# A change to a kernel

A Trainium2 kernel in Tile for eight cores. Each change is traced through the code before it is run; then its result is given, and at the end why.

## The inputs

From the reference program:

~~~python
kernel_name = 'mk_seq_postln_d1_jaxref_r8_26aad3'
_drawn_inputs = setup_float32
def setup_float32(seed: int=0):
    np.random.seed(seed)
    _w = jnp.asarray
    def _L0_attn_setup():
        import jax, jax.numpy as jnp
        import numpy as np
        import math
        NUM_HEADS = 8
        D_HEAD = 128
        DEPTH = 1
        LAMBDA_INIT = 0.8 - 0.6 * math.exp(-0.3 * DEPTH)
        EPS = 1e-05
        key = jax.random.key(0)
        ks = jax.random.split(key, 10)
        B, N, D = (2, 256, 128)
        s = 0.02
        return {'X': jax.random.normal(ks[0], (B, N, D), jnp.float32), 'Wq': jax.random.normal(ks[1], (2 * D_HEAD * NUM_HEADS, D), jnp.float32) * s, 'Wk': jax.random.normal(ks[2], (2 * D_HEAD * NUM_HEADS, D), jnp.float32) * s, 'Wv': jax.random.normal(ks[3], (2 * D_HEAD * NUM_HEADS, D), jnp.float32) * s, 'Wo': jax.random.normal(ks[4], (D, 2 * D_HEAD * NUM_HEADS), jnp.float32) * s, 'lambda_q1': jax.random.normal(ks[5], (NUM_HEADS, D_HEAD), jnp.float32) * 0.1, 'lambda_k1': jax.random.normal(ks[6], (NUM_HEADS, D_HEAD), jnp.float32) * 0.1, 'lambda_q2': jax.random.normal(ks[7], (NUM_HEADS, D_HEAD), jnp.float32) * 0.1, 'lambda_k2': jax.random.normal(ks[8], (NUM_HEADS, D_HEAD), jnp.float32) * 0.1, 'rms_scale': jnp.ones((2 * D_HEAD,), jnp.float32)}
    _L0_attn_in = _L0_attn_setup()
    def _L0_ffn_setup():
        import jax, jax.numpy as jnp
        import numpy as np
        NUM_EXPERTS = 8
        EXPERT_CAPACITY = 2.0
        key = jax.random.key(0)
        k1, k2, k3, k4 = jax.random.split(key, 4)
        B, T, C, H, E = (4, 512, 128, 512, NUM_EXPERTS)
        x = jax.random.normal(k1, (B, T, C), jnp.float32)
        gate_w = jax.random.normal(k2, (C, E), jnp.float32) * 0.02
        w1 = jax.random.normal(k3, (E, C, H), jnp.float32) * 0.02
        w2 = jax.random.normal(k4, (E, H, C), jnp.float32) * 0.02
        return {'x': x, 'gate_w': gate_w, 'w1': w1, 'w2': w2}
    _L0_ffn_in = _L0_ffn_setup()
    _d = {'L0_attn_X': _L0_attn_in['X'], 'L0_attn_Wq': _L0_attn_in['Wq'], 'L0_attn_Wk': _L0_attn_in['Wk'], 'L0_attn_Wv': _L0_attn_in['Wv'], 'L0_attn_Wo': _L0_attn_in['Wo'], 'L0_attn_lambda_q1': _L0_attn_in['lambda_q1'], 'L0_attn_lambda_k1': _L0_attn_in['lambda_k1'], 'L0_attn_lambda_q2': _L0_attn_in['lambda_q2'], 'L0_attn_lambda_k2': _L0_attn_in['lambda_k2'], 'L0_attn_rms_scale': _L0_attn_in['rms_scale'], 'L0_ffn_gate_w': _L0_ffn_in['gate_w'], 'L0_ffn_w1': _L0_ffn_in['w1'], 'L0_ffn_w2': _L0_ffn_in['w2']}
    _x0 = _d['L0_attn_X']
    _d['L0_attn_X'] = jax.random.normal(jax.random.fold_in(jax.random.key(0), 1), (2, 1024, 128), dtype=_x0.dtype)
    del _x0
    return _d
def setup_float32(seed=0):
    import zlib
    import numpy as np
    out = dict(_drawn_inputs(seed))
    spreads = {'L0_attn_rms_scale': (1.0, 0.2)}
    factors = {'L0_attn_lambda_k2': 3.025, 'L0_ffn_gate_w': 5.373, 'L0_ffn_w1': 4.805, 'L0_ffn_w2': 4.739}
    for name, (base, spread) in spreads.items():
        noise = np.random.default_rng([zlib.crc32(name.encode()), seed]).standard_normal(out[name].shape)
        drawn = base * np.exp(spread * noise) if base else spread * noise
        out[name] = jnp.asarray(drawn.astype(out[name].dtype))
    for name, factor in factors.items():
        out[name] = (out[name] * factor).astype(out[name].dtype)
    return out
def setup_inputs():
    return {k: jnp.asarray(v).astype(jnp.bfloat16) for k, v in setup_float32(0).items()}
~~~

## The kernel

This version passes the check below.

~~~python
import math
import concourse.bass as bass
from concourse import mybir
from concourse.libnrt import PhysicalAddress, get_dma_mask_from_physical, logical_to_physical_core_id
from concourse.masks import make_identity
F32 = mybir.dt.float32
F16 = mybir.dt.float16
BF = mybir.dt.bfloat16
ALU = mybir.AluOpType
ACTF = mybir.ActivationFunctionType
ENG = mybir.EngineType
LAMBDA_INIT = 0.8 - 0.6 * math.exp(-0.3)
SCALE = 1.0 / math.sqrt(128.0)
EPS = 1e-5
GROUP = [list(range(8))]
ROUNDS = 4
CAND = 32
S_MIN = 1.0
S_MAX = 32768.0
def input_shard_spec():
    return {"L0_attn_X": ("core_a", None, None)}
def kernel(tc, ins, outs):
    nc = tc.nc
    with tc.manual_schedule(engines={ENG.PE, ENG.Activation, ENG.DVE, ENG.Pool, ENG.SP}):
        kernel_body(tc, nc, ins, outs)
def kernel_body(tc, nc, ins, outs):
    X = ins["L0_attn_X"]
    out = outs[0]
    with tc.sbuf_pool(name="cst", bufs=1) as cst, tc.sbuf_pool(
        name="work", bufs=3
    ) as work, tc.psum_pool(name="pM", bufs=1) as pM:
        wqo = cst.tile([128, 2, 128], BF, name="wqo")
        wko = cst.tile([128, 2, 128], BF, name="wko")
        wvo = cst.tile([128, 2, 128], BF, name="wvo")
        woo = cst.tile([128, 128, 2], BF, name="woo")
        wq0 = cst.tile([128, 2, 128], BF, name="wq0")
        wk0 = cst.tile([128, 2, 128], BF, name="wk0")
        xk = cst.tile([128, 8, 128], BF, name="xk")
        w1 = cst.tile([128, 8, 512], BF, name="w1")
        w2 = cst.tile([128, 8, 4, 128], BF, name="w2")
        gw = cst.tile([128, 8], BF, name="gw")
        gs = cst.tile([128, 2], BF, name="gs")
        lam4 = cst.tile([8, 4, 128], BF, name="lam4")
        Wq, Wk, Wv, Wo = (ins["L0_attn_W" + c] for c in "qkvo")
        pairs = "(p j) d -> p j d"
        z = cst.tile([128, 2, 128], F32, name="z")
        warm = cst.tile([128, 512], BF, name="warm")
        idb = cst.tile([128, 128], BF, name="idb")
        nc.scalar.dma_start(out=xk[:], in_=X[0].rearrange("(p t) d -> p t d", t=8))
        pid_sp = nc.sync.partition_id()
        hrow = bass.ds(pid_sp * 256, 256)
        nc.scalar.dma_start(out=wq0[:], in_=Wq[0:256, :].rearrange(pairs, j=2))
        nc.scalar.dma_start(out=wk0[:], in_=Wk[0:256, :].rearrange(pairs, j=2))
        nc.vector.memset(warm[:], 0.0)
        make_identity(nc, idb[:])
        nc.scalar.preload_act_table_set("natural_log_exp_and_others")
        nc.sync.dma_start(out=wqo[:], in_=Wq[hrow, :].rearrange(pairs, j=2))
        nc.sync.dma_start(out=wko[:], in_=Wk[hrow, :].rearrange(pairs, j=2))
        nc.sync.dma_start(out=gw[:], in_=ins["L0_ffn_gate_w"][:, :])
        nc.sync.dma_start(out=gs[:], in_=ins["L0_attn_rms_scale"].rearrange("(p j) -> p j", j=2))
        nc.sync.dma_start(out=woo[:], in_=Wo[:, hrow].rearrange("d (p j) -> d p j", j=2))
        nc.sync.dma_start(out=wvo[:], in_=Wv[hrow, :].rearrange(pairs, j=2))
        for i, n in enumerate(("lambda_q1", "lambda_k1", "lambda_q2", "lambda_k2")):
            nc.sync.dma_start(out=lam4[:, i], in_=ins["L0_attn_" + n][:, :])
        idf = cst.tile([128, 128], F32, name="idf")
        idh = cst.tile([128, 136], F16, name="idh")
        onesf = cst.tile([128, 128], F32, name="onesf")
        onesb = cst.tile([128, 128], BF, name="onesb")
        onesh = cst.tile([128, 128], F16, name="onesh")
        mhalf = cst.tile([128, 2], F32, name="mhalf")
        epst = cst.tile([128, 1], F32, name="epst")
        xk1 = cst.tile([128, 8, 130], BF, name="xk1")
        nc.vector.memset(onesb[:], 1.0)
        nc.vector.memset(onesf[:], 1.0)
        nc.vector.memset(onesh[:], 1.0)
        nc.vector.memset(mhalf[:], -0.5)
        nc.vector.memset(epst[:], EPS)
        nc.vector.memset(xk1[:, :, 128:130], 1.0)
        ci = cst.tile([128, CAND], mybir.dt.int32, name="ci")
        cand = cst.tile([128, ROUNDS, CAND], F32, name="cand")
        step = cst.tile([128, ROUNDS, CAND], F32, name="step")
        nc.vector.tensor_copy(idf[:], idb[:])
        nc.vector.tensor_copy(idh[:, 0:128], idb[:])
        nc.gpsimd.tensor_copy(xk1[:, 0:4, 0:128], xk[:, 0:4])
        nc.gpsimd.tensor_copy(xk1[:, 4:8, 0:128], xk[:, 4:8])
        allo = cst.tile([128, 2, 2, 4, 128], BF, name="allo")
        xoT = cst.tile([128, 256], BF, name="xoT")
        xT = cst.tile([128, 8, 128], BF, name="xT")
        M0 = cst.tile([128, 256], F16, name="M0")
        ownM = cst.tile([128, 256], F16, name="ownM")
        ownG = cst.tile([128, 264], F16, name="ownG")
        allM = cst.tile([128, 8, 256], F16, name="allM")
        allG = cst.tile([128, 8, 264], F16, name="allG")
        QT = cst.tile([128, 8, 512], F16, name="QT")
        nlam = cst.tile([128, 8], F32, name="nlam")
        acc = cst.tile([128, 2, 136], F32, name="acc")
        gsf = cst.tile([128, 2], F32, name="gsf")
        gwc = cst.tile([128, 8], F32, name="gwc")
        gwl = cst.tile([128, 8], F16, name="gwl")
        woT = cst.tile([128, 2, 136], F16, name="woT")
        rall = cst.tile([128, 8, 2, 2], F32, name="rall")
        okc = cst.tile([128, 1], F32, name="okc")
        flag = cst.tile([1, 1], mybir.dt.int32, name="flag")
        pid = nc.vector.partition_id()
        pid_pool = nc.gpsimd.partition_id()
        own_x = xk[:].rearrange("p (j c) d -> p j c d", j=2)[:, :, bass.ds(pid % 4, 1)].rearrange("p j o d -> p j (o d)")
        x1 = cst.tile([128, 2, 128], F32, name="x1")
        x1b = cst.tile([128, 2, 128], BF, name="x1b")
        x1lo = cst.tile([128, 2, 128], BF, name="x1lo")
        x1T = cst.tile([128, 256], BF, name="x1T")
        p = cst.tile([128, 2, 8], F32, name="p")
        pall = cst.tile([128, 8, 16], F32, name="pall")
        tall = cst.tile([128, 8, 2], F32, name="tall")
        wm = cst.tile([128, 2, 8], F32, name="wm")
        st = cst.tile([128, 2, 6], F32, name="st")
        mv = cst.tile([128, 2, 2], F32, name="mv")
        rstd = cst.tile([128, 2], F32, name="rstd")
        fin = cst.tile([128, 2, 128], BF, name="fin")
        def rstd_of(j):
            nc.scalar.activation(rstd[:, j : j + 1], mv[:, j, 1:2], ACTF.Ln, bias=epst[:])
            nc.scalar.activation(rstd[:, j : j + 1], rstd[:, j : j + 1], ACTF.Exp, scale=-0.5)
        mxn = cst.tile([128, 2], F32, name="mxn")
        gd = cst.tile([128, 2, 8], F32, name="gd")
        se = cst.tile([128, 2], F32, name="se")
        pe = cst.tile([128, 2, 8], F32, name="pe")
        def gate_max(j):
            nc.vector.tensor_reduce(mxn[:, j : j + 1], acc[:, j, 128:136], axis=mybir.AxisListType.X, op=ALU.max)
        def gate_sub(j):
            nc.vector.tensor_scalar(gd[:, j], acc[:, j, 128:136], mxn[:, j : j + 1], None, op0=ALU.subtract)
        def gate_exp(j):
            nc.scalar.activation(
                pe[:, j], gd[:, j], ACTF.Exp, scale=rstd[:, j : j + 1], accum_out=se[:, j : j + 1]
            )
        def x1b_of(j):
            nc.vector.tensor_scalar(
                x1b[:, j], acc[:, j, 0:128], mv[:, j, 0:1], rstd[:, j : j + 1], op0=ALU.subtract, op1=ALU.mult
            )
        def x1T_of(j, t):
            nc.tensor.transpose(t[:], x1b[:, j], idb[:])
            nc.vector.tensor_copy(x1T[:, j * 128 : j * 128 + 128], t[:])
        def gate_p(j):
            nc.vector.reciprocal(se[:, j : j + 1], se[:, j : j + 1])
            nc.vector.tensor_scalar(p[:, j], pe[:, j], se[:, j : j + 1], None, op0=ALU.mult)
        ve = cst.tile([128, 1], F32, name="ve")
        gt = cst.tile([128, 8], F32, name="gt")
        gq = cst.tile([128, 8], F32, name="gq")
        def gate_half(j):
            nc.vector.tensor_scalar(
                gd[:, j], acc[:, j, 128:136], mxn[:, j : j + 1], 0.5, op0=ALU.subtract, op1=ALU.mult
            )
        def rstd_pool(j):
            nc.vector.tensor_scalar(ve[:], mv[:, j, 1:2], EPS, None, op0=ALU.add)
            nc.gpsimd.tensor_tensor(rstd[:, j : j + 1], ve[:], mhalf[:, 0:1], op=ALU.pow)
        def gate_tanh(j):
            nc.scalar.activation(gt[:], gd[:, j], ACTF.Tanh, scale=rstd[:, j : j + 1])
            nc.vector.tensor_scalar(gq[:], gt[:], -1.0, 1.0, op0=ALU.mult, op1=ALU.add)
            nc.vector.reciprocal(gq[:], gq[:])
            nc.vector.scalar_tensor_tensor(
                out=pe[:, j], in0=gt[:], scalar=1.0, in1=gq[:], op0=ALU.add, op1=ALU.mult, accum_out=se[:, j : j + 1]
            )
        EARLY = 8
        SOON = (1, 2, 3, 4, 0, 5)
        hps = {}
        hts = {}
        def f1_mm(e, j, half=None):
            if (e, j) not in hps:
                pool, tag = (pM, "mB") if (e, j) == (0, 0) else (py, "Y") if j == 0 and 4 <= e < 7 else (ph, "h")
                hps[e, j] = pool.tile([128, 4, 128], F32, tag=tag, name="h")
            for k in range(4) if half is None else (2 * half, 2 * half + 1):
                nc.tensor.matmul(
                    hps[e, j][:, k], lhsT=w1[:, e, bass.ds(k, 128, 4)], rhs=x1T[:, j * 128 : j * 128 + 128],
                    start=True, stop=True,
                )
        def f1_gelu(e, j):
            hts[e, j] = work.tile([128, 4, 128], BF, tag="hT", bufs=16, name="hT")
            nc.scalar.activation(hts[e, j][:], hps[e, j][:], ACTF.Gelu)
        def norm(rs, lam, us, js, P):
            t1 = {}
            for j in js:
                nc.vector.reciprocal(rs[:, j], us[j][:, :, 128])
            for j in js:
                t1[j] = work.tile([128, 128], F32, tag="t1%d" % j, name="t1")
                nc.vector.tensor_scalar(
                    t1[j][:], us[j][:, 1, 0:128], rs[:, j, 1:2], lam, op0=ALU.mult, op1=ALU.mult
                )
            for j in js:
                nc.vector.scalar_tensor_tensor(
                    out=P[:, j], in0=us[j][:, 0, 0:128], scalar=rs[:, j, 0:1], in1=t1[j][:],
                    op0=ALU.mult, op1=ALU.add,
                )
        def fmisc(shape, dt):
            v = hps[2, 0][:].rearrange("p k n -> p (k n)").bitcast(dt)
            if len(shape) == 2:
                return v[:, 0 : shape[1]]
            return v[:, 0 : shape[1] * shape[2]].rearrange("p (a b) -> p a b", a=shape[1])
        def safe_attention(x1p):
            with tc.sbuf_pool(name="fb", bufs=1) as fb:
                nc.scalar.preload_act_table_set("natural_log_exp_and_others")
                xTf = fb.tile([128, 8, 128], F32, name="xTf")
                xoTf = fb.tile([128, 256], F32, name="xoTf")
                nc.vector.tensor_copy(xTf[:], xT[:])
                nc.vector.tensor_copy(xoTf[:], xoT[:])
                nc.vector.tensor_copy(acc[:, :, 0:128], own_x)
                t = fmisc([128, 2, 8], F32)
                for j in range(2):
                    nc.tensor.matmul(
                        t[:, j], lhsT=xoTf[:, j * 128 : j * 128 + 128], rhs=gwc[:], start=True, stop=True
                    )
                nc.vector.tensor_copy(acc[:, :, 128:136], t[:])
                with tc.For_i(0, 8, 1) as h:
                    rows = bass.ds(h * 256, 256)
                    wq = fb.tile([128, 2, 128], BF, tag="wq", name="wq")
                    wk = fb.tile([128, 2, 128], BF, tag="wk", name="wk")
                    nc.sync.dma_start(out=wq[:], in_=Wq[rows, :].rearrange("(m p) d -> p m d", m=2))
                    nc.sync.dma_start(out=wk[:], in_=Wk[rows, :].rearrange("(m p) d -> p m d", m=2))
                    us = fb.tile([128, 2, 2, 129], F32, tag="us", name="us")
                    with tc.For_i(0, 2, 1) as m:
                        wqm = fb.tile([128, 128], BF, tag="wqm", name="wqm")
                        wkm = fb.tile([128, 128], BF, tag="wkm", name="wkm")
                        nc.vector.tensor_copy(wqm[:], wq[:, bass.ds(m, 1)].rearrange("p o d -> p (o d)"))
                        nc.vector.tensor_copy(wkm[:], wk[:, bass.ds(m, 1)].rearrange("p o d -> p (o d)"))
                        Mf = fb.tile([128, 128], F32, tag="Mf", name="Mf")
                        Qf = fb.tile([128, 128], F32, tag="Qf", name="Qf")
                        t = fmisc([128, 128], F32)
                        nc.tensor.matmul(t[:], lhsT=wqm[:], rhs=wkm[:], start=True, stop=True)
                        nc.vector.tensor_copy(Mf[:], t[:])
                        with tc.For_i(0, 2, 1) as j:
                            xj = fb.tile([128, 128], F32, tag="xj", name="xj")
                            nc.vector.tensor_copy(xj[:], xoTf[:, bass.ds(j * 128, 128)])
                            t = fmisc([128, 128], F32)
                            nc.tensor.matmul(t[:], lhsT=Mf[:], rhs=xj[:], start=True, stop=True)
                            nc.vector.tensor_copy(Qf[:], t[:])
                            s = [hps[k, 0][:].rearrange("p k n -> p (k n)") for k in (0, 3)]
                            for k in range(2):
                                nc.tensor.matmul(
                                    s[k], lhsT=Qf[:],
                                    rhs=xTf[:, 4 * k : 4 * k + 4].rearrange("p t q -> p (t q)"), start=True, stop=True,
                                )
                            mx2 = fb.tile([128, 2], F32, tag="mx2", name="mx2")
                            mx = fb.tile([128, 1], F32, tag="mx", name="mx")
                            e = fb.tile([128, 8, 128], F16, tag="e", name="fe")
                            eT = fb.tile([128, 8, 128], F16, tag="eT", name="feT")
                            for k in range(2):
                                nc.vector.tensor_reduce(mx2[:, k : k + 1], s[k], axis=mybir.AxisListType.X, op=ALU.max)
                            nc.vector.tensor_reduce(mx[:], mx2[:], axis=mybir.AxisListType.X, op=ALU.max)
                            nc.vector.tensor_scalar(mx[:], mx[:], -SCALE, None, op0=ALU.mult)
                            for k in range(2):
                                nc.scalar.activation(
                                    e[:, 4 * k : 4 * k + 4].rearrange("p t q -> p (t q)"), s[k], ACTF.Exp, scale=SCALE,
                                    bias=mx[:],
                                )
                            t = fmisc([128, 8, 128], F16)
                            for k in range(8):
                                nc.tensor.transpose(t[:, k], e[:, k], idh[:, 0:128])
                            nc.vector.tensor_copy(eT[:], t[:])
                            u = fmisc([128, 129], F32)
                            for k in range(8):
                                nc.tensor.matmul(
                                    u[:], lhsT=eT[:, k], rhs=xk1[:, k, 0:129], start=(k == 0), stop=(k == 7)
                                )
                            nc.vector.tensor_copy(us[:, bass.ds(j, 1), bass.ds(m, 1)].rearrange("p o m f -> p (o m f)"), u[:])
                    P = fb.tile([128, 2, 128], F16, tag="P", name="fP")
                    PT = fb.tile([128, 2, 128], F16, tag="PT", name="fPT")
                    ss = fb.tile([128, 2], F32, tag="ss", name="fss")
                    junk = fb.tile([128, 128], F32, tag="junk", name="fjunk")
                    rs = fb.tile([128, 2, 2], F32, tag="rs", name="frs")
                    lam = fb.tile([128, 1], F32, tag="lam", name="flam")
                    nc.vector.tensor_copy(lam[:], nlam[:, bass.ds(h, 1)])
                    norm(rs, lam[:], [us[:, j] for j in range(2)], (0, 1), P)
                    t = fmisc([128, 2, 128], F16)
                    for j in range(2):
                        nc.tensor.transpose(t[:, j], P[:, j], idh[:, 0:128])
                    nc.vector.tensor_copy(PT[:], t[:])
                    for j in range(2):
                        gn = fmisc([128, 264], F32)
                        nc.tensor.matmul(
                            gn[:], lhsT=PT[:, j], rhs=allG[:, bass.ds(h, 1)].rearrange("p o f -> p (o f)"),
                            start=True, stop=True,
                        )
                        nc.vector.tensor_tensor_reduce(
                            out=junk[:], in0=gn[:, 0:128], in1=P[:, j], scale=1.0 / 256, scalar=EPS,
                            op0=ALU.mult, op1=ALU.add, accum_out=ss[:, j : j + 1],
                        )
                        nc.scalar.activation(ss[:, j : j + 1], ss[:, j : j + 1], ACTF.Ln)
                        nc.scalar.activation(ss[:, j : j + 1], ss[:, j : j + 1], ACTF.Exp, scale=-0.5)
                        nc.vector.scalar_tensor_tensor(
                            out=acc[:, j], in0=gn[:, 128:264], scalar=ss[:, j : j + 1], in1=acc[:, j],
                            op0=ALU.mult, op1=ALU.add,
                        )
                for j in range(2):
                    nc.vector.bn_stats(st[:, j], acc[:, j, 0:128])
                    nc.vector.bn_aggr(mv[:, j], st[:, j])
                for j in range(2):
                    gate_max(j)
                    gate_sub(j)
                    rstd_of(j)
                    x1b_of(j)
                    gate_exp(j)
                    gate_p(j)
                    if j:
                        nc.tensor.transpose(x1p[:], x1b[:, j], idb[:])
                    else:
                        x1T_of(j, fmisc([128, 128], BF))
                nc.scalar.preload_act_table_set("gelu_and_others")
                for e in SOON:
                    for k in range(4):
                        nc.tensor.matmul(
                            hps[2, 0][:, k], lhsT=w1[:, e, bass.ds(k, 128, 4)], rhs=x1T[:, 0:128], start=True, stop=True
                        )
                    nc.scalar.activation(hts[e, 0][:], hps[2, 0][:], ACTF.Gelu)
                for e in range(EARLY):
                    if e not in SOON:
                        f1_mm(e, 0)
        def misc(shape, dt, tag="mA", name="misc"):
            return pM.tile(shape, dt, tag=tag, name=name)
        with tc.psum_pool(name="pS", bufs=3) as pS, tc.psum_pool(name="pU", bufs=3) as pU:
            def heat(n, cols=512):
                t = pU.tile([128, 512], F32, tag="U", name="heat") if cols == 256 else misc([128, 512], F32, "mA")
                for _ in range(n):
                    nc.tensor.matmul(t[:, 0:cols], lhsT=warm[:, 0:128], rhs=warm[:, 0:cols], start=True, stop=True)
            def maps(dst, wq, wk, ts):
                for j in range(2):
                    for m in range(2):
                        nc.tensor.matmul(
                            ts[m][:], lhsT=wq[m * 64 : m * 64 + 64, j], rhs=wk[m * 64 : m * 64 + 64, j],
                            start=(j == 0), stop=(j == 1),
                        )
                nc.scalar.copy(dst[:, 0:128], ts[0][:])
                nc.vector.tensor_copy(dst[:, 128:256], ts[1][:])
            def own_maps():
                maps(ownM, wqo, wko, [pU.tile([128, 128], F32, tag="U", name="pmap") for _ in range(2)])
            def own_gate():
                nc.vector.tensor_copy(gsf[:], gs[:])
                t = misc([128, 8], F32, tag="mB", name="pgm")
                nc.tensor.matmul(t[:], lhsT=onesb[:], rhs=gw[:], start=True, stop=True)
                nc.vector.scalar_tensor_tensor(
                    out=gwc[:], in0=t[:], scalar=-1.0 / 128, in1=gw[:], op0=ALU.mult, op1=ALU.add
                )
                nc.vector.tensor_copy(idh[:, 128:136], gwc[:])
            def own_wo():
                t = misc([128, 2, 136], F32, tag="mA", name="pwo")
                for j in range(2):
                    nc.tensor.matmul(t[:, j], lhsT=woo[:, :, j], rhs=idh[:], start=True, stop=True)
                for j in range(2):
                    nc.vector.tensor_scalar(
                        woT[:, j], t[:, j], gsf[:, j : j + 1], 1.0 - LAMBDA_INIT, op0=ALU.mult, op1=ALU.mult
                    )
            def own_gn():
                t = misc([128, 264], F32, tag="mB", name="pgn")
                for j in range(2):
                    nc.tensor.matmul(t[:, 0:128], lhsT=wvo[:, j], rhs=wvo[:, j], start=(j == 0), stop=(j == 1))
                for j in range(2):
                    nc.tensor.matmul(t[:, 128:264], lhsT=wvo[:, j], rhs=woT[:, j], start=(j == 0), stop=(j == 1))
                nc.vector.tensor_copy(ownG[:], t[:])
            pid_pe = nc.tensor.partition_id()
            heat(7, 256)
            tq = pS.tile([128, 2, 128], BF, tag="S", name="pxo")
            for j in range(2):
                nc.tensor.transpose(
                    tq[:, j], xk[:, bass.ds(pid_pe % 4 + 4 * j, 1), :].rearrange("p o d -> p (o d)"), idb[:]
                )
            nc.vector.tensor_copy(xoT[:], tq[:].rearrange("p j q -> p (j q)"))
            tk = [pS.tile([128, 4, 128], BF, tag="S", name="pxk") for _ in range(2)]
            def keys(k0):
                for k in (k0, k0 + 1):
                    nc.tensor.transpose(tk[k0 // 4][:, k % 4], xk[:, k], idb[:])
            keys(0)
            nc.scalar.copy(xT[:, 0:2], tk[0][:, 0:2])
            maps(M0, wq0, wk0, [misc([128, 128], F32, tag=tag, name="pmap") for tag in ("mA", "mB")])
            own_maps()
            def emit_q(h, src):
                if h == 0:
                    for m, eng in ((0, nc.vector.tensor_copy), (1, nc.scalar.copy)):
                        t = misc([128, 256], F32, tag="mA" if m == 0 else "mB", name="pq0")
                        nc.tensor.matmul(
                            t[:], lhsT=src[:, m * 128 : m * 128 + 128], rhs=xoT[:], start=True, stop=True
                        )
                        eng(QT[:, h, m * 256 : m * 256 + 256], t[:])
                    return
                t = pS.tile([128, 512], F32, tag="S", name="pq")
                for m in range(2):
                    nc.tensor.matmul(
                        t[:, m * 256 : m * 256 + 256], lhsT=src[:, m * 128 : m * 128 + 128], rhs=xoT[:],
                        start=True, stop=True,
                    )
                nc.vector.tensor_copy(QT[:, h], t[:])
            emit_q(0, M0)
            keys(2)
            nc.scalar.copy(xT[:, 2:4], tk[0][:, 2:4])
            keys(4)
            keys(6)
            nc.vector.tensor_copy(xT[:, 4:8], tk[1][:])
            ls = cst.tile([8, 2], F32, name="ls")
            le = cst.tile([8, 2], F32, name="le")
            def lam_a():
                pr = work.tile([8, 128], F32, name="pr")
                for i in range(2):
                    nc.vector.tensor_tensor_reduce(
                        out=pr[:], in0=lam4[:, 2 * i], in1=lam4[:, 2 * i + 1], scale=1.0, scalar=0.0,
                        op0=ALU.mult, op1=ALU.add, accum_out=ls[:, i : i + 1],
                    )
                nc.scalar.activation(le[:], ls[:], ACTF.Exp)
                nc.vector.tensor_tensor(gwl[:], gwc[:], idh[:, 128:136], op=ALU.subtract)
            def lam_b():
                nl8 = cst.tile([8, 1], F32, name="nl8")
                nc.vector.scalar_tensor_tensor(
                    out=nl8[:], in0=le[:, 1:2], scalar=-LAMBDA_INIT, in1=le[:, 0:1], op0=ALU.add, op1=ALU.subtract
                )
                dl = cst.tile([8, 8], F32, name="dl")
                nc.vector.tensor_scalar(dl[:], idf[0:8, 0:8], nl8[:], None, op0=ALU.mult)
                return dl
            def lam_c(dl):
                t = misc([128, 3, 8], F32, name="plam")
                nc.tensor.matmul(t[:, 0], lhsT=onesf[0:8, :], rhs=dl[:], start=True, stop=True)
                for j in range(2):
                    for k, g in enumerate((idh[:, 128:136], gwl[:])):
                        nc.tensor.matmul(
                            t[:, 1 + j], lhsT=xoT[:, j * 128 : j * 128 + 128], rhs=g, start=(k == 0), stop=(k == 1),
                        )
                nc.vector.tensor_copy(nlam[:], t[:, 0])
                nc.vector.tensor_copy(acc[:, :, 128:136], t[:, 1:3])
                nc.vector.tensor_copy(acc[:, :, 0:128], own_x)
            U = {}
            E = {}
            PP = {}
            def unit_of(i):
                j, r = divmod(i - 8, 28)
                return 1 + r // 4, j, r % 4
            def qk(i):
                s = pS.tile([128, 512], F32, tag="S", name="S")
                if i < 8:
                    nc.tensor.matmul(s[:], lhsT=xT[:, i], rhs=QT[:, 0], start=True, stop=True)
                else:
                    h, j, u = unit_of(i)
                    qv = QT[:, h].rearrange("p (m j q) -> p m j q", m=2, j=2)[:, :, j]
                    for k in range(2):
                        nc.tensor.matmul(
                            s[:, k * 256 : k * 256 + 256].rearrange("p (m q) -> p m q", m=2),
                            lhsT=xT[:, 2 * u + k], rhs=qv, start=True, stop=True,
                        )
                e = work.tile([128, 4, 128], F16, tag="E", bufs=8, name="E")
                nc.scalar.activation(e[:].rearrange("p a q -> p (a q)"), s[:], ACTF.Exp, scale=SCALE)
                E[i] = e
            def pv(i):
                if i < 8:
                    h, u = 0, i
                    todo = [(j, m, i, m * 2 + j) for j in range(2) for m in range(2)]
                else:
                    h, j, u = unit_of(i)
                    todo = [(j, m, 2 * u + k, k * 2 + m) for k in range(2) for m in range(2)]
                if u == 0:
                    for j in sorted({x[0] for x in todo}):
                        U[h, j] = pU.tile([128, 2, 129], F32, tag="U", name="U")
                e = E.pop(i)
                for j, m, k, a in todo:
                    nc.tensor.matmul(
                        U[h, j][:, m], lhsT=e[:, a], rhs=xk1[:, k, 0:129],
                        start=(k == 0 and m == 0), stop=(k == 7 and m == 1), skip_group_check=True,
                    )
            def u_norm(h, j):
                P = work.tile([128, 2, 128], F16, tag="P", name="P")
                norm(rall[:, h], nlam[:, h : h + 1], {j: U[h, j][:]}, (j,), P)
                PP[h, j] = [P[:, j]]
            def u_t(h, j, tag="mA", eng=nc.scalar.copy):
                tp = (py if tag == "Y" else pM).tile([128, 128], F16, tag=tag, name="tp")
                nc.tensor.transpose(tp[:], PP[h, j][0], idh[:, 0:128])
                PT = work.tile([128, 128], F16, tag="PT", name="PT")
                eng(PT[:], tp[:])
                PP[h, j].append(PT)
            def u_gn(h, j, tag="mB"):
                if (h, j) in ((0, 1), (5, 1)):
                    gn = pU.tile([128, 264], F32, tag="U", name="gn")
                elif tag == "Y":
                    gn = py.tile([128, 264], F32, tag="Y", name="gn")
                else:
                    gn = misc([128, 264], F32, tag=tag, name="gn")
                nc.tensor.matmul(gn[:], lhsT=PP[h, j][1][:], rhs=allG[:, h], start=True, stop=True)
                PP[h, j].append(gn)
            def u_ss(h, j, eng="pool"):
                eng = "act" if (h, j) == (5, 1) else eng
                P, PT, gn = PP[h, j]
                ss = work.tile([128, 1], F32, tag="ss", name="ss")
                junk = work.tile([128, 128], F32, tag="junk", name="junk")
                nc.vector.tensor_tensor_reduce(
                    out=junk[:], in0=gn[:, 0:128], in1=P, scale=1.0 / 256, scalar=EPS,
                    op0=ALU.mult, op1=ALU.add, accum_out=ss[:],
                )
                PP[h, j].append(ss)
                if eng == "pool":
                    u_r(h, j, eng)
            def u_r(h, j, eng="act"):
                ss = PP[h, j].pop()
                r = work.tile([128, 1], F32, tag="r", name="r")
                if eng == "pool":
                    nc.gpsimd.tensor_tensor(r[:], ss[:], mhalf[:, 0:1], op=ALU.pow)
                else:
                    nc.scalar.activation(r[:], ss[:], ACTF.Ln)
                    nc.scalar.activation(r[:], r[:], ACTF.Exp, scale=-0.5)
                PP[h, j].append(r)
            def u_acc(h, j):
                P, PT, gn, r = PP[h, j]
                nc.vector.scalar_tensor_tensor(
                    out=acc[:, j], in0=gn[:, 128:264], scalar=r[:], in1=acc[:, j], op0=ALU.mult, op1=ALU.add,
                )
            UNITS = [(0, 0), (0, 1)] + [(h, j) for j in range(2) for h in range(1, 8)]
            STAGES = {}
            def at(i, f, k):
                STAGES.setdefault(i, []).append((f, UNITS[k]))
            for k in range(16):
                e = 4 * k + 6
                n, t, g, a = e, e + 5, e + 7, e + 9
                if k < 2:
                    n, t, g, a = ((12, 14, 16, 19), (14, 18, 20, 22))[k]
                if k == 13:
                    t, g, a = 61, 63, 99
                for slot, fs in ((n, (u_norm,)), (t, (u_t,)), (g, (u_gn, u_ss)), (a, (u_acc,))):
                    if slot < 64:
                        for f in fs:
                            at(slot, f, k)
            NT = 64
            LAG = 3
            for i in range(NT):
                qk(i)
                if i == 1:
                    own_gate()
                if i == 2:
                    own_wo()
                if i == 4:
                    own_gn()
                    with tc.collective(replica_groups=GROUP, shared_outs=[allM[:], allG[:]], sems=2) as cc:
                        rm, rg = cc.sems
                        cc.remote_dma_broadcast_einops(allM[:], ownM[:], remote_sem=rm, repeat="R p f -> S p R f")
                        cc.remote_dma_broadcast_einops(allG[:], ownG[:], remote_sem=rg, repeat="R p f -> S p R f")
                        cc.wait_inc(rm, 16, acquire=[allM[:]])
                        cc.wait_inc(rg, 16, acquire=[allG[:]])
                    nc.gpsimd.iota(ci[:], [[1, CAND]], base=1, channel_multiplier=0)
                    for r in range(ROUNDS):
                        nc.gpsimd.tensor_scalar(cand[:, r], ci[:], float(CAND) ** -(r + 1), None, op0=ALU.mult)
                        nc.gpsimd.memset(step[:, r], float(CAND) ** -(r + 1))
                    nc.gpsimd.memset(allo[:], 0.0)
                if i == 7:
                    lam_a()
                if i == 9:
                    dl = lam_b()
                if i == 11:
                    lam_c(dl)
                if i >= LAG:
                    pv(i - LAG)
                for f, (h, j) in STAGES.get(i, ()):
                    f(h, j)
                if i == 5:
                    emit_q(1, allM[:, 1])
                if i >= 9 and i % 4 == 1 and i < 33:
                    emit_q((i - 1) // 4, allM[:, (i - 1) // 4])
                if i == 48:
                    nc.vector.bn_stats(st[:, 0], acc[:, 0, 0:128])
                    gate_max(0)
                if i == 49:
                    nc.vector.bn_aggr(mv[:, 0], st[:, 0])
                    gate_sub(0)
                if i == 50:
                    rstd_of(0)
                if i == 51:
                    x1b_of(0)
                    gate_exp(0)
                if i == 53:
                    x1T_of(0, misc([128, 128], BF, tag="mA", name="x1p"))
                    gate_p(0)
                if i % 4 < 2 and i >= 36:
                    for _ in range(3):
                        nc.vector.memset(z[0:1, 0, 0:1], 0.0)
                if i == 12:
                    nc.vector.memset(w1[0:1, 0, 0:1], 0.0)
                    nc.vector.memset(w2[0:1, 0, 0, 0:1], 0.0)
                    nc.sync.dma_start(out=w1[:], in_=ins["L0_ffn_w1"].rearrange("e c h -> c e h"))
                    nc.sync.dma_start(out=w2[:], in_=ins["L0_ffn_w2"].rearrange("e (p k) c -> p e k c", k=4))
            pv(NT - 3)
            pv(NT - 2)
            pv(NT - 1)
            u_t(6, 1)
            nc.scalar.preload_act_table_set("gelu_and_others")
            u_r(5, 1, "pool")
            u_norm(7, 1)
            u_gn(6, 1)
        with tc.psum_pool(name="ph", bufs=3, reuse_waits="tile") as ph, tc.psum_pool(
            name="py", bufs=3, reuse_waits="tile"
        ) as py:
            f1_mm(1, 0)
            u_t(7, 1, "Y")
            f1_gelu(1, 0)
            u_ss(6, 1, "act")
            u_r(6, 1, "pool")
            u_acc(5, 1)
            f1_mm(2, 0)
            f1_gelu(2, 0)
            f1_mm(3, 0)
            f1_gelu(3, 0)
            u_gn(7, 1, "Y")
            f1_mm(4, 0)
            f1_gelu(4, 0)
            okr = work.tile([128, 32], F32, name="okr")
            rv = rall[:].rearrange("p h j m -> p (h j m)")
            nc.vector.tensor_scalar(okr[:], rv, 1.0 / S_MAX, None, op0=ALU.is_ge)
            nc.vector.scalar_tensor_tensor(
                out=okr[:], in0=rv, scalar=1.0 / S_MIN, in1=okr[:], op0=ALU.is_le, op1=ALU.mult, accum_out=okc[:]
            )
            okp = misc([1, 1], F32, tag="mA", name="okp")
            nc.tensor.matmul(okp[:], lhsT=okc[:], rhs=onesf[:, 0:1], start=True, stop=True)
            u_ss(7, 1, "act")
            u_r(7, 1, "pool")
            u_acc(6, 1)
            nc.vector.tensor_scalar(flag[:], okp[:], 128 * 32 - 0.5, None, op0=ALU.is_lt)
            u_acc(7, 1)
            f1_mm(0, 0)
            f1_gelu(0, 0)
            nc.vector.bn_stats(st[:, 1], acc[:, 1, 0:128])
            nc.vector.bn_aggr(mv[:, 1], st[:, 1])
            rstd_pool(1)
            gate_max(1)
            gate_half(1)
            unsafe = nc.values_load(flag[0:1, 0:1], min_val=0, max_val=1)
            f1_mm(5, 0)
            f1_gelu(5, 0)
            f1_mm(6, 0)
            f1_mm(7, 0)
            heat(3)
            x1b_of(1)
            gate_tanh(1)
            gate_p(1)
            x1p = misc([128, 128], BF, tag="mA", name="x1p")
            nc.tensor.transpose(x1p[:], x1b[:, 1], idb[:])
            with tc.If(unsafe > 0, preferred_fallthrough_block=True):
                safe_attention(x1p)
            nc.vector.tensor_copy(x1T[:, 128:256], x1p[:])
            with tc.collective(replica_groups=GROUP, shared_outs=[pall[:]], sems=1) as cc:
                (recv,) = cc.sems
                cc.remote_dma_broadcast_einops(
                    pall[:], p[:].rearrange("p j e -> p (j e)"), remote_sem=recv, repeat="R p f -> S p R f"
                )
                cc.wait_inc(recv, 16, acquire=[pall[:]])
            Y, YT = {}, {}
            TILES = (
                (((0, 0), (1, 0), (2, 0)), "Y"),
                (((3, 0), (4, 0)), "Y"),
                (((5, 0), (6, 0), (7, 0), (0, 1)), "Y"),
                (((1, 1), (2, 1), (3, 1), (4, 1)), "h"),
                (((5, 1), (6, 1), (7, 1)), "h"),
            )
            def f2(e, j, half):
                if (e, j) not in Y:
                    es, tag = next((es, tag) for es, tag in TILES if (e, j) in es)
                    pool = py if tag == "Y" else ph
                    t = pool.tile([128, len(es), 128], F32, tag=tag, name="Y")
                    for k, x in enumerate(es):
                        YT[x] = t[:, k:]
                        Y[x] = t[:, k]
                y = Y[e, j]
                for k in (2 * half, 2 * half + 1):
                    nc.tensor.matmul(y, lhsT=hts[e, j][:, k], rhs=w2[:, e, k], start=(k == 0), stop=(k == 3))
            resid = {}
            base = {}
            kks = {}
            cmps = {}
            later = {}
            def probs(b, i):
                return pall[:].rearrange("p r (j e) -> p (r j) e", j=2)[:, 8 * b : 8 * b + 8, bass.ds(i, 1)]
            def search_cmp(r, b):
                cmp = cmps[b] = work.tile([128, 8, CAND], F16, tag="cmp%d" % b, name="cmp")
                cd = cand[:, r].unsqueeze(1).to_broadcast([128, 8, CAND])
                if r < 2:
                    v = probs(b, pid).to_broadcast([128, 8, CAND])
                else:
                    v = resid[b][:].unsqueeze(2).to_broadcast([128, 8, CAND])
                if r == 0:
                    nc.vector.tensor_tensor(cmp[:], v, cd, op=ALU.is_ge)
                    return
                k = kks[b]
                o = 1 - b
                if o in later:
                    ro, ko = later.pop(o)
                    new = work.tile([128, 8], F32, tag="resid%d" % o, name="resid")
                    old = probs(o, pid).rearrange("p k o -> p (k o)") if ro == 1 else resid[o][:]
                    nc.vector.tensor_scalar(new[:], old, ko[:], None, op0=ALU.subtract)
                    resid[o] = new
                nc.vector.scalar_tensor_tensor(
                    out=cmp[:], in0=v, scalar=k[:], in1=cd, op0=ALU.subtract, op1=ALU.is_ge
                )
                if r + 1 < ROUNDS:
                    later[b] = (r, k)
                if r == 1:
                    base[b] = k
                else:
                    ks = work.tile([128, 1], F32, tag="ks%d" % b, name="ks")
                    nc.gpsimd.tensor_tensor(ks[:], k[:], base[b][:], op=ALU.add)
                    base[b] = ks
            def search_cnt(r, b):
                cmp = cmps[b]
                cnt = misc([128, CAND], F32, "m" + "AB"[b])[:]
                for k in range(8):
                    nc.tensor.matmul(cnt, lhsT=onesh[:], rhs=cmp[:, k], start=(k == 0), stop=(k == 7))
                kk = kks[b] = work.tile([128, 1], F32, tag="kk%d" % b, bufs=ROUNDS, name="kk")
                cj = work.tile([128, CAND], F32, tag="cj", name="cj")
                nc.vector.scalar_tensor_tensor(
                    out=cj[:], in0=cnt, scalar=255.5, in1=step[:, r], op0=ALU.is_ge, op1=ALU.mult, accum_out=kk[:]
                )
                if r + 1 == ROUNDS:
                    nc.vector.tensor_tensor(thr2[:, b : b + 1], kk[:], base[b][:], op=ALU.add)
            thr2 = cst.tile([128, 2], F32, name="thr2")
            def thresholds():
                with tc.collective(replica_groups=GROUP, shared_outs=[tall[:]], sems=1) as cc:
                    (recv,) = cc.sems
                    cc.remote_dma_broadcast_einops(tall[:], thr2[:], remote_sem=recv, repeat="R p f -> S p R f")
                    cc.wait_inc(recv, 16, acquire=[tall[:]])
            def weights():
                tv = tall[:, :, bass.ds(pid // 4, 1)].rearrange("p e o -> p o e").to_broadcast([128, 2, 8])
                nc.vector.tensor_tensor(wm[:], p[:], tv, op=ALU.is_ge)
                nc.vector.tensor_tensor(wm[:], wm[:], p[:], op=ALU.mult)
            st2 = work.tile([128, 2, 6], F32, tag="st", name="st2")
            mv2 = work.tile([128, 2, 2], F32, tag="mv", name="mv2")
            rstd2 = work.tile([128, 2], F32, name="rstd2")
            zp, YW, begun = {}, {}, set()
            def weigh(j, es, eng):
                if j not in zp:
                    zp[j] = misc([128, 128], F32, "m" + "AB"[j])
                yw = work.tile([128, len(es), 128], BF, tag="yw", bufs=6, name="yw")
                for k, e in enumerate(es):
                    YW[e, j] = yw[:, k]
                if eng == "act":
                    for k, e in enumerate(es):
                        nc.scalar.activation(yw[:, k], Y[e, j], ACTF.Copy, scale=wm[:, j, e : e + 1])
                else:
                    nc.vector.tensor_tensor(
                        yw[:], YT[es[0], j][:, 0 : len(es)],
                        wm[:, j, es[0] : es[0] + len(es)].unsqueeze(2).to_broadcast([128, len(es), 128]), op=ALU.mult,
                    )
            def add_up(j, terms, last=False):
                for i, t in enumerate(terms):
                    nc.tensor.matmul(
                        zp[j][:], lhsT=idb[:], rhs=t, start=(j not in begun),
                        stop=(last and i == len(terms) - 1), skip_group_check=True,
                    )
                    begun.add(j)
            def ln_stats(j):
                nc.vector.bn_stats(st2[:, j], zp[j][:])
                nc.vector.bn_aggr(mv2[:, j], st2[:, j])
            def ln_rstd(j):
                nc.scalar.activation(
                    rstd2[:, j : j + 1], mv2[:, j, 1:2], ACTF.Abs_reciprocal_sqrt, bias=epst[:]
                )
            def ln_out(j):
                nc.vector.tensor_scalar(
                    fin[:, j], zp[j][:], mv2[:, j, 0:1], rstd2[:, j : j + 1], op0=ALU.subtract, op1=ALU.mult
                )
            for j in range(2):
                nc.gpsimd.tensor_scalar(
                    x1[:, j], acc[:, j, 0:128], mv[:, j, 0:1], rstd[:, j : j + 1], op0=ALU.subtract, op1=ALU.mult
                )
                nc.gpsimd.tensor_tensor(x1lo[:, j], x1[:, j], x1b[:, j], op=ALU.subtract)
            search_cmp(0, 0)
            search_cmp(0, 1)
            for e in range(EARLY):
                if e not in SOON:
                    f1_gelu(e, 0)
            n1, n2, n3 = 2 * EARLY, 0, 0
            for c in "yyyyyyyyyyyyffcffycffycffycffycffycffycffycyyyyyyyyyyyyy":
                if c == "f":
                    f1_mm(n1 // 2 % 8, n1 // 16, n1 % 2)
                    if n1 % 2:
                        f1_gelu(n1 // 2 % 8, n1 // 16)
                    n1 += 1
                elif c == "c":
                    r, b = divmod(n3, 2)
                    search_cnt(r, b)
                    n3 += 1
                    if r + 1 < ROUNDS:
                        search_cmp(r + 1, b)
                    if n3 == 2 * ROUNDS:
                        thresholds()
                elif c == "y":
                    j, e = divmod(n2 // 2, 8)
                    f2(e, j, n2 % 2)
                    n2 += 1
            nc.scalar.preload_act_table_set("abs_reciprocal_sqrt_and_small")
            weights()
            weigh(0, (0, 1, 2), "dve")
            weigh(0, (5, 6, 7), "act")
            weigh(0, (3, 4), "dve")
            weigh(1, (0,), "act")
            weigh(1, (1, 2), "dve")
            for j in range(2):
                add_up(j, (x1b[:, j], x1lo[:, j]))
            add_up(0, [YW[e, 0] for e in (0, 1, 2, 3, 4, 5, 6, 7)], True)
            nc.vector.bn_stats(st2[:, 0], zp[0][:])
            weigh(1, (3, 4), "dve")
            weigh(1, (5, 6, 7), "act")
            add_up(1, [YW[e, 1] for e in range(8)], True)
            nc.vector.bn_aggr(mv2[:, 0], st2[:, 0])
            ln_rstd(0)
            nc.vector.bn_stats(st2[:, 1], zp[1][:])
            ln_out(0)
            nc.vector.bn_aggr(mv2[:, 1], st2[:, 1])
            ln_rstd(1)
            ln_out(1)
        parts = [(j, slice(0, 128)) for j in range(2)]
        with tc.collective(replica_groups=GROUP, shared_outs=[allo[:]], sems=len(parts)) as cc:
            for arm in tc.SwitchCoreId([ENG.Pool]):
                rank = arm.logical % 8
                chip = [
                    PhysicalAddress.from_phys(
                        logical_to_physical_core_id(arm.logical - rank + r, arm.node_id_4), node_id=arm.node_id_4
                    )
                    for r in range(8)
                ]
                masks = [get_dma_mask_from_physical(c.phys, chip[0].phys) for c in chip]
                for (j, part), sem in zip(parts, cc.sems):
                    cc.remote_dma(
                        allo[part, rank // 4, j, rank % 4], fin[part, j], remote_sem=sem, pid=chip[0].pnc,
                        routing_id=chip[0].rid, dma_engine_mask=masks[rank],
                    )
                if rank == 0:
                    for (j, part), sem in zip(parts, cc.sems):
                        cc.wait_inc(sem, sum(bin(m).count("1") for m in masks), acquire=[allo[part, :, j]])
        rows = out.rearrange("b (p j c) d -> p b j (c d)", j=2, c=4)
        for i, (j, part) in enumerate(parts):
            eng = nc.scalar if i % 2 else nc.sync
            eng.dma_start(out=rows[part, :, j], in_=allo[part, :, j].rearrange("p b c d -> p b (c d)"))
~~~

## The check

Each version is built for the chip and then run in the instruction-level simulator with its race detector on. The run must end, and the outputs must be finite and agree with the reference within bounds. A version can fail by a data race, a semaphore race, a deadlock, NaN or inf, wrong values, a read of memory that it has not written, or a refusal by the build. The simulator fills memory that was never written with NaN and refuses most reads of bytes that still belong to an earlier tile. Tile gives a tile its slot at its first write; tiles of one tag take their slots in the order in which the code first writes them, while other ready work may be reordered; a deadlock over slots is found when the kernel is built.

## Change 1, to the kernel above

~~~diff
--- before.py
+++ after.py
@@ -79,6 +79,8 @@
         ci = cst.tile([128, CAND], mybir.dt.int32, name="ci")
         cand = cst.tile([128, ROUNDS, CAND], F32, name="cand")
         step = cst.tile([128, ROUNDS, CAND], F32, name="step")
+        candl = cst.tile([128, CAND + 1], F32, name="candl")
+        stepl = [cst.tile([128, CAND + 1], F32, name="stepl%d" % b) for b in range(2)]
         nc.vector.tensor_copy(idf[:], idb[:])
         nc.vector.tensor_copy(idh[:, 0:128], idb[:])
         nc.gpsimd.tensor_copy(xk1[:, 0:4, 0:128], xk[:, 0:4])
@@ -537,6 +539,10 @@
                     for r in range(ROUNDS):
                         nc.gpsimd.tensor_scalar(cand[:, r], ci[:], float(CAND) ** -(r + 1), None, op0=ALU.mult)
                         nc.gpsimd.memset(step[:, r], float(CAND) ** -(r + 1))
+                    nc.gpsimd.memset(candl[:, CAND:], -4.0)
+                    nc.gpsimd.tensor_copy(candl[:, 0:CAND], cand[:, ROUNDS - 1])
+                    for t in stepl:
+                        nc.gpsimd.memset(t[:], float(CAND) ** -ROUNDS)
                     nc.gpsimd.memset(allo[:], 0.0)
                 if i == 7:
                     lam_a()
@@ -665,12 +671,13 @@
             def probs(b, i):
                 return pall[:].rearrange("p r (j e) -> p (r j) e", j=2)[:, 8 * b : 8 * b + 8, bass.ds(i, 1)]
             def search_cmp(r, b):
-                cmp = cmps[b] = work.tile([128, 8, CAND], F16, tag="cmp%d" % b, name="cmp")
-                cd = cand[:, r].unsqueeze(1).to_broadcast([128, 8, CAND])
+                n = CAND + (r + 1 == ROUNDS)
+                cmp = cmps[b] = work.tile([128, 8, n], F16, tag="cmp%d%d" % (b, n), name="cmp")
+                cd = (cand[:, r] if n == CAND else candl[:]).unsqueeze(1).to_broadcast([128, 8, n])
                 if r < 2:
-                    v = probs(b, pid).to_broadcast([128, 8, CAND])
+                    v = probs(b, pid).to_broadcast([128, 8, n])
                 else:
-                    v = resid[b][:].unsqueeze(2).to_broadcast([128, 8, CAND])
+                    v = resid[b][:].unsqueeze(2).to_broadcast([128, 8, n])
                 if r == 0:
                     nc.vector.tensor_tensor(cmp[:], v, cd, op=ALU.is_ge)
                     return
@@ -690,21 +697,22 @@
                 if r == 1:
                     base[b] = k
                 else:
-                    ks = work.tile([128, 1], F32, tag="ks%d" % b, name="ks")
+                    ks = work.tile([128, 1], F32, tag="ks%d" % b, name="ks") if r + 1 < ROUNDS else stepl[b][:, CAND:]
                     nc.gpsimd.tensor_tensor(ks[:], k[:], base[b][:], op=ALU.add)
                     base[b] = ks
             def search_cnt(r, b):
                 cmp = cmps[b]
-                cnt = misc([128, CAND], F32, "m" + "AB"[b])[:]
+                last = r + 1 == ROUNDS
+                n = CAND + last
+                cnt = misc([128, n], F32, "m" + "AB"[b])[:]
                 for k in range(8):
                     nc.tensor.matmul(cnt, lhsT=onesh[:], rhs=cmp[:, k], start=(k == 0), stop=(k == 7))
-                kk = kks[b] = work.tile([128, 1], F32, tag="kk%d" % b, bufs=ROUNDS, name="kk")
-                cj = work.tile([128, CAND], F32, tag="cj", name="cj")
+                kk = kks[b] = None if last else work.tile([128, 1], F32, tag="kk%d" % b, bufs=ROUNDS, name="kk")
+                cj = work.tile([128, n], F32, tag="cj%d" % n, name="cj")
                 nc.vector.scalar_tensor_tensor(
-                    out=cj[:], in0=cnt, scalar=255.5, in1=step[:, r], op0=ALU.is_ge, op1=ALU.mult, accum_out=kk[:]
-                )
-                if r + 1 == ROUNDS:
-                    nc.vector.tensor_tensor(thr2[:, b : b + 1], kk[:], base[b][:], op=ALU.add)
+                    out=cj[:], in0=cnt, scalar=255.5, in1=stepl[b][:] if last else step[:, r], op0=ALU.is_ge,
+                    op1=ALU.mult, accum_out=thr2[:, b : b + 1] if last else kk[:],
+                )
             thr2 = cst.tile([128, 2], F32, name="thr2")
             def thresholds():
                 with tc.collective(replica_groups=GROUP, shared_outs=[tall[:]], sems=1) as cc:
@@ -786,14 +794,13 @@
             weigh(0, (5, 6, 7), "act")
             weigh(0, (3, 4), "dve")
             weigh(1, (0,), "act")
-            weigh(1, (1, 2), "dve")
+            weigh(1, (1, 2, 3, 4), "dve")
+            weigh(1, (5, 6, 7), "act")
             for j in range(2):
                 add_up(j, (x1b[:, j], x1lo[:, j]))
-            add_up(0, [YW[e, 0] for e in (0, 1, 2, 3, 4, 5, 6, 7)], True)
+            add_up(0, [YW[e, 0] for e in (0, 1, 2, 5, 6, 7, 3, 4)], True)
+            add_up(1, [YW[e, 1] for e in range(8)], True)
             nc.vector.bn_stats(st2[:, 0], zp[0][:])
-            weigh(1, (3, 4), "dve")
-            weigh(1, (5, 6, 7), "act")
-            add_up(1, [YW[e, 1] for e in range(8)], True)
             nc.vector.bn_aggr(mv2[:, 0], st2[:, 0])
             ln_rstd(0)
             nc.vector.bn_stats(st2[:, 1], zp[1][:])
~~~

### Trace

1. The hunks in order.
- Hunk 1: new SBUF tiles in `cst`, `candl` [128, 33] F32 and `stepl[0]`, `stepl[1]` [128, 33] F32.
- Hunk 2: at i == 4 on Pool, `candl` column 32 becomes -4.0, columns 0..31 copy `cand[:, 3]`, and both `stepl` tiles are filled with 32^-4.
- Hunk 3: `search_cmp` uses n = 33 in round 3, with tags `cmp032`, `cmp033`, `cmp132`, `cmp133`.
- Hunk 4: in round 3 `ks` becomes `stepl[b][:, CAND:]`. `search_cnt` widens `cnt` (PSUM tags mA/mB) to 33 columns, uses tags `cj32`/`cj33`, and accumulates straight into `thr2[:, b]`. The final DVE add is dropped.
- Hunk 5: the `weigh(1, ...)` calls are merged and moved ahead of `add_up`, the order in `add_up(0)` changes, and `bn_stats` of `zp[0]` follows `add_up(1)`.

2. Who writes `candl` and `stepl` before the first read? `memset(candl[:, CAND:], -4.0)` writes column 32. `tensor_copy(candl[:, 0:CAND], cand[:, ROUNDS - 1])` writes 0..31, so all 33 are covered. `cand[:, 3]` is written by the Pool `tensor_scalar` in the loop just above. Pool reads it back on the same partitions, each Q7 core its own sixteen, so the Trainium skill's warning about one core reading another's partitions does not apply; Tile also tracks the read after write. `for t in stepl` rebinds `t` in the body scope, but the helpers that use `t` bind it themselves. The slice `[:, CAND:]` has the same form as `t[:, k:]`. No column is left unwritten.

3. Does the extra column compute the base? In round 3, `in0=v, scalar=k, in1=cd, op0=subtract, op1=is_ge` tests v - k >= -4.0 in column 32. `v` is `resid[b]`, a probability minus earlier steps, and k is a sum of steps no larger than about 1, so the test is always true and all 8 slices hold 1.0. The eight matmuls with `onesh` give 8 * 128 = 1024, which is at least 255.5, so column 32 yields 1.0 * `stepl[b][:, 32]`. Columns 0..31 yield 0 or 2^-20 each, as `step[:, 3]` did.

4. Is `stepl[b][:, 32]` the right base? At r = 1, `base[b] = k`, the round 0 result. At r = 2, ks = round 1 result + base. At r = 3, `nc.gpsimd.tensor_tensor(ks[:], k[:], base[b][:])` adds the round 2 result into column 32. The accumulated sum is then base + n * 2^-20, what the removed add of `kk` and `base` produced. Every partial sum is a multiple of 2^-20 near or below 1, hence exact in fp32 whatever the order. The thresholds are unchanged.

5. Is the Pool write ordered before the DVE read? `search_cmp(3, b)` issues it and `search_cnt(3, b)` comes later, with `in1=stepl[b][:]` covering the written column. Tile tracks that overlap and generates the semaphore. The older Pool memset of the same tile is a tracked write on the same Pool lanes. Nothing reads `stepl` between, so there is no write-after-read case. `ks[:]` on a slice matches `fmisc(...)` followed by `t[:]`.

6. Does `None` in `kks[b]` reach a use? The string has eight `c` characters: (0,0), (0,1), up to (3,0), (3,1). First trip: cnt(0,0), then cmp(1,0), which sets `later[0]`. Next, cnt(0,1) and cmp(1,1), which pops 0 and makes `resid[0]`. Middle: cmp(2,0) pops 1, and cmp(2,1) pops 0. Last: cmp(3,0) pops 1, cmp(3,1) finds `later` empty, then cnt(3,0) and cnt(3,1) set None and no `search_cmp` follows. `accum_out=thr2[...] if last else kk[:]` never evaluates `None[:]`. `thr2` is bound before the first call.

7. Are the 33-wide operands legal? `cmp[:, k]` starts at 66k bytes; for F16 the Trainium skill's SBUF page requires only a multiple of the element size, 2 bytes, so odd row lengths are fine. `cnt` is 132 bytes per partition, inside one 2 KiB bank, and each of the eight matmuls addresses the same 33 columns with start on k = 0. The DVE count reads one PSUM operand, `cnt`, and one SBUF operand, `stepl`, which respects the limit of one PSUM tensor input. `cj33` matches the shape of both inputs. The accumulator target `thr2[:, b : b + 1]` is fp32 SBUF [128, 1], like `kk`.

8. Is `thr2` complete before the broadcast? `thresholds()` runs at n3 == 8, after both accumulator writes, and `remote_dma_broadcast_einops(tall[:], thr2[:], ...)` reads both columns. The dependency moves from the removed `tensor_tensor` to the accumulating instruction, which names the same bytes as output. No explicit wait belonged to the removed add.

9. Pool slots: each of `cmp033` and `cmp133` has one tile, `cj33` two, against three buffers. Growth in SBUF is a few KiB, far from a limit. For `yw` with 6 buffers the calls are now (0,1,2), (5,6,7), (3,4) for j = 0 and (0), (1,2,3,4), (5,6,7) for j = 1. That is six tiles for six slots, so no reuse remains; previously a seventh had to wait. Could the earlier move of j = 1 work wait on `add_up(0)`? No slot forces it.

10. Does the merged `weigh` index correctly? `TILES` holds ((1,1), (2,1), (3,1), (4,1)) in one "h" tile of length 4, so `YT[1, 1][:, 0:4]` covers exactly those experts and `wm[:, 1, 1:5]` matches them. The loop stores YW for 1..4. Expert 0 comes from its own call and 5..7 from the third, so all eight keys exist before `add_up(1, ...)`.

11. Could two engines meet on one PSUM bank? Third Y tile: (5,0), (6,0), (7,0) and (0,1) are all read by ACT. First h tile is read only by DVE, second only by ACT. `zp[0]` in mA is read by `bn_stats` after `add_up(0)`, while PE writes `zp[1]` in mB, another bank. `zp` tiles first get written in the order mA, mB and wait for the round 3 `cnt` reads, whose results feed the weights anyway.

12. Is there a cycle among the queues? DVE: weights, three weighs, `bn_stats(0)`. ACT: (5,6,7), (0), (5,6,7), then `ln_rstd(0)`. PE: both x1 pairs, `add_up(0)`, `add_up(1)`. PE waits only on weighs that stand earlier on DVE and ACT; `bn_stats(0)` waits only on PE work that waits on those. The chain runs one way. The new order 0,1,2,5,6,7,3,4 names all eight once, with stop on the last, and `begun` keeps start on the `x1b` term.

13. Nothing traced breaks. The riskiest new access is the DVE read of `stepl[b]` with its last column refreshed by Pool; it closes with `in1=stepl[b][:]`, a tracked read after `gpsimd.tensor_tensor(ks[:], ...)`. The arithmetic is exact and the six `yw` tiles fit. The forecast is a pass.

Verdict before the run: it passes the check (chance of passing: 92 in 100).

### Result

The version passed the check.

## Why change 1 passed

A near version deadlocked:

~~~text
concourse.bass_interp.DeadlockException: Deadlock detected!
Tile stepl_160 (needed by I-324, InstMemset from kernel.py::545) is waiting for a slot of tag 'stepl' (without tag= or offset=, a tile's tag is its name) of pool 'cst' (bufs=1); all of that tag's slots are held by stepl_159.
Tile gn_568 (needed by I-569, InstMatmult from kernel.py::479) is waiting for a slot of tag 'mB' of pool 'pM' (bufs=1); all of that tag's slots are held by gn_490.
If the tiles on a line above must be live at the same time, raise bufs= for their tag or give some of them another tag.
[cut]
~~~

From that version to this one:

~~~diff
--- before.py
+++ after.py
@@ -81,5 +81,5 @@
         step = cst.tile([128, ROUNDS, CAND], F32, name="step")
         candl = cst.tile([128, CAND + 1], F32, name="candl")
-        stepl = [cst.tile([128, CAND + 1], F32, name="stepl") for _ in range(2)]
+        stepl = [cst.tile([128, CAND + 1], F32, name="stepl%d" % b) for b in range(2)]
         nc.vector.tensor_copy(idf[:], idb[:])
         nc.vector.tensor_copy(idh[:, 0:128], idb[:])
@@ -795,12 +795,11 @@
             weigh(0, (3, 4), "dve")
             weigh(1, (0,), "act")
-            weigh(1, (1, 2), "dve")
+            weigh(1, (1, 2, 3, 4), "dve")
+            weigh(1, (5, 6, 7), "act")
             for j in range(2):
                 add_up(j, (x1b[:, j], x1lo[:, j]))
-            add_up(0, [YW[e, 0] for e in (0, 1, 2, 3, 4, 5, 6, 7)], True)
+            add_up(0, [YW[e, 0] for e in (0, 1, 2, 5, 6, 7, 3, 4)], True)
+            add_up(1, [YW[e, 1] for e in range(8)], True)
             nc.vector.bn_stats(st2[:, 0], zp[0][:])
-            weigh(1, (3, 4), "dve")
-            weigh(1, (5, 6, 7), "act")
-            add_up(1, [YW[e, 1] for e in range(8)], True)
             nc.vector.bn_aggr(mv2[:, 0], st2[:, 0])
             ln_rstd(0)
~~~

The easiest place to break is the pair of `stepl` tiles. Pool `cst` has `bufs=1`, and the message says that a tile's tag without `tag=` or `offset=` is its name. So, unless `bufs=` is raised for their tag, each list entry needs its own name or tag: `name="stepl%d" % b` gives `stepl0` and `stepl1`, two tags with one slot each.

Both tiles must be live together. `for t in stepl: nc.gpsimd.memset(...)` fills both at `i == 4`, and each is last read by `in1=stepl[b][:] if last else step[:, r]` in round 3.

The near version used `name="stepl"` twice. Its message says `stepl_160`, needed by the memset I-324, waits while `stepl_159` holds the only slot. That slot frees after the round 3 reads, which lie behind this memset. The memset stands in Pool's order before the `pow` in `u_r`. Likely this is why `gn_490` stays held and `gn_568` waits on tag `mB`: `u_acc` needs that `r` before it can read `gn`. The list of waits is cut, so this second link is not fully printed.

The arithmetic holds too. Column 32 of `candl` is -4.0, so its count is 1024, and `accum_out` adds the base held in `stepl[b][:, CAND:]` to the round 3 steps.

The trace in hindsight. The forecast was right. One clause is too strong: step 12 says that PE waits only on weighs, yet `add_up` also reads `x1lo`, which Pool writes earlier; this closes no cycle. Steps 3, 4 and 5 decided the arithmetic and the ordering: 8 * 128 = 1024, multiples of 2^-20, and a tracked Pool write before the DVE read. Step 6's eight counts and step 9's six `yw` calls against seven before recount correctly.

The gap is the slot of `stepl`. Step 1 names `stepl[0]` and `stepl[1]`, but step 9 checks only the work-pool tags, and no step tests two long-lived tiles in `cst` with one buffer against their names. Step 9's "far from a limit" was not added up; the passed build settles that space suffices. The pass settles the rest for the simulator; a chip run is not run.

To carry over. When a change creates several tiles in a list in a pool with `bufs=1`, check that each has its own tag (without `tag=` or `offset=`, its own name), or that `bufs=` is raised for their tag, if a later one is written before an earlier one is last read.
